# Early-batch router logits computed transposed with the gate as stationary operand, and the step schedule and scratch buffers that go with it

A Trainium2 kernel in raw Bass, reviewed for correctness before it was run.

## The reference

~~~python
import numpy as np
import jax
import jax.numpy as jnp
def _softmax(x, axis=-1):
    return jax.nn.softmax(x, axis=axis)
def _gelu(x):
    return jax.nn.gelu(x, approximate=True)
def _silu(x):
    return jax.nn.silu(x)
def _sigmoid(x):
    return jax.nn.sigmoid(x)
def _layernorm(x, axis=-1, eps=1e-05):
    m = jnp.mean(x, axis=axis, keepdims=True)
    v = jnp.var(x, axis=axis, keepdims=True)
    return (x - m) / jnp.sqrt(v + eps)
def _scatter_add(tgt, idx, src, axis=0):
    return tgt.at[idx].add(src)
def _segment_sum(src, seg, n):
    return jax.ops.segment_sum(src, seg, n)
kernel_name = 'mk_xattn_ffn_d1_seqx_r4_b57ee9'
def setup_inputs(seed: int=0):
    np.random.seed(seed)
    _w = jnp.asarray
    def _rec_inputs():
        import jax
        import jax.numpy as jnp
        _rk = jax.random.key(seed)
        x = -0.0002928 + 1 * jax.random.normal(jax.random.fold_in(_rk, 1), (32, 256, 256), jnp.float32)
        _lenS = 256 - jax.random.randint(jax.random.fold_in(_rk, 7), (32,), 0, max(1, 256 // 4) + 1, jnp.int32)
        _lenS2 = 256 - jax.random.randint(jax.random.fold_in(_rk, 8), (32,), 0, max(1, 256 // 4) + 1, jnp.int32)
        _ctx_1024P = jax.random.normal(jax.random.fold_in(_rk, 11), (32, 16, 256), jnp.float32)
        _ctx_1024c = jax.random.dirichlet(jax.random.fold_in(_rk, 511), 0.3 * jnp.ones((16,), jnp.float32), (32, 256))
        _ctx_1024t = jnp.einsum('bsk,bkd->bsd', _ctx_1024c, _ctx_1024P)
        _ctx_1024t = _ctx_1024t * jax.lax.rsqrt(jnp.mean(jnp.square(_ctx_1024t)) + 1e-12) * 0.953939
        ctx_1024 = -1.39393e-06 + 0.999914 * (_ctx_1024t + 0.3 * jax.random.normal(jax.random.fold_in(_rk, 611), (32, 256, 256), jnp.float32))
        fside_Bx1xSxS2_0 = -4.48278e-06 + 1.00019 * jax.random.normal(jax.random.fold_in(_rk, 12), (32, 1, 256, 256), jnp.float32)
        return (x, ctx_1024, fside_Bx1xSxS2_0)
    x, ctx_1024, fside_Bx1xSxS2_0 = _rec_inputs()
    def _L0_xattn_setup():
        import jax, jax.numpy as jnp
        import numpy as np
        B, S, D_FF = (2, 512, 256)
        NUM_HEADS, D_KV = (16, 64)
        INNER = NUM_HEADS * D_KV
        key = jax.random.key(seed)
        ks = jax.random.split(key, 8)
        scale = 1.0 / np.sqrt(D_FF)
        return {'q': jax.random.normal(ks[0], (B, S, D_FF), jnp.float32), 'k': jax.random.normal(ks[1], (B, S, D_FF), jnp.float32), 'v': jax.random.normal(ks[2], (B, S, D_FF), jnp.float32), 'attn_mask': jax.random.normal(ks[3], (B, 1, S, S), jnp.float32), 'Wq': jax.random.normal(ks[4], (INNER, D_FF), jnp.float32) * scale, 'Wk': jax.random.normal(ks[5], (INNER, D_FF), jnp.float32) * scale, 'Wv': jax.random.normal(ks[6], (INNER, D_FF), jnp.float32) * scale, 'Wo': jax.random.normal(ks[7], (D_FF, INNER), jnp.float32) * scale, 'num_heads': NUM_HEADS}
    _L0_xattn_all = _L0_xattn_setup()
    _L0_xattn_in = {k: v for k, v in _L0_xattn_all.items() if k in ('Wq', 'Wk', 'Wv', 'Wo')}
    del _L0_xattn_all
    def _L0_ffn_setup():
        import jax, jax.numpy as jnp
        import numpy as np
        from jax import lax
        DIM = 256
        INTER = 128
        N_EXPERTS = 16
        TOPK = 4
        ROUTE_SCALE = 2.5
        VOCAB = 8000
        def _silu_and_mul(gu):
            gate, up = jnp.split(gu, 2, axis=-1)
            return jax.nn.silu(gate) * up
        key = jax.random.key(seed)
        ks = jax.random.split(key, 8)
        x = jax.random.normal(ks[0], (2, 128, DIM), dtype=jnp.float32)
        input_ids = jax.random.randint(ks[1], (2, 128), 0, VOCAB)
        s = 0.02
        gate_w = jax.random.normal(ks[2], (N_EXPERTS, DIM), dtype=jnp.float32) * s
        gate_b = jax.random.normal(ks[3], (N_EXPERTS,), dtype=jnp.float32) * s
        w13 = jax.random.normal(ks[4], (N_EXPERTS, 2 * INTER, DIM), dtype=jnp.float32) * s
        w2 = jax.random.normal(ks[5], (N_EXPERTS, DIM, INTER), dtype=jnp.float32) * s
        w13_s = jax.random.normal(ks[6], (2 * INTER, DIM), dtype=jnp.float32) * s
        w2_s = jax.random.normal(ks[7], (DIM, INTER), dtype=jnp.float32) * s
        return {'x': x, 'input_ids': input_ids, 'gate_w': gate_w, 'gate_b': gate_b, 'w13': w13, 'w2': w2, 'w13_s': w13_s, 'w2_s': w2_s}
    _L0_ffn_all = _L0_ffn_setup()
    _L0_ffn_in = {k: v for k, v in _L0_ffn_all.items() if k in ('input_ids', 'gate_w', 'gate_b', 'w13', 'w2', 'w13_s', 'w2_s')}
    del _L0_ffn_all
    return {'x': x, 'ctx_1024': ctx_1024, 'fside_Bx1xSxS2_0': fside_Bx1xSxS2_0, 'L0_xattn_Wq': _L0_xattn_in['Wq'], 'L0_xattn_Wk': _L0_xattn_in['Wk'], 'L0_xattn_Wv': _L0_xattn_in['Wv'], 'L0_xattn_Wo': _L0_xattn_in['Wo'], 'L0_ffn_input_ids': _L0_ffn_in['input_ids'], 'L0_ffn_gate_w': _L0_ffn_in['gate_w'], 'L0_ffn_gate_b': _L0_ffn_in['gate_b'], 'L0_ffn_w13': _L0_ffn_in['w13'], 'L0_ffn_w2': _L0_ffn_in['w2'], 'L0_ffn_w13_s': _L0_ffn_in['w13_s'], 'L0_ffn_w2_s': _L0_ffn_in['w2_s']}
def reference(x, ctx_1024, fside_Bx1xSxS2_0, L0_xattn_Wq, L0_xattn_Wk, L0_xattn_Wv, L0_xattn_Wo, L0_ffn_input_ids, L0_ffn_gate_w, L0_ffn_gate_b, L0_ffn_w13, L0_ffn_w2, L0_ffn_w13_s, L0_ffn_w2_s):
    import jax
    import jax.numpy as jnp
    def _L0_xattn_ref(q, k, v, attn_mask, Wq, Wk, Wv, Wo, num_heads):
        import jax, jax.numpy as jnp
        import numpy as np
        B, S, D_FF = (2, 512, 256)
        NUM_HEADS, D_KV = (16, 64)
        INNER = NUM_HEADS * D_KV
        b, s, _ = q.shape
        def proj_heads(x, W):
            y = jnp.einsum('bsd,ed->bse', x, W)
            return y.reshape(b, s, num_heads, -1).transpose(0, 2, 1, 3)
        qh = proj_heads(q, Wq)
        kh = proj_heads(k, Wk)
        vh = proj_heads(v, Wv)
        scores = jnp.einsum('bhqd,bhkd->bhqk', qh, kh) + attn_mask
        probs = jax.nn.softmax(scores, axis=-1)
        ctx = jnp.einsum('bhqk,bhkd->bhqd', probs, vh)
        ctx = ctx.transpose(0, 2, 1, 3).reshape(b, s, -1)
        return jnp.einsum('bse,de->bsd', ctx, Wo)
    def _L0_ffn_ref(x, input_ids, gate_w, gate_b, w13, w2, w13_s, w2_s):
        import jax, jax.numpy as jnp
        import numpy as np
        from jax import lax
        DIM = 256
        INTER = 128
        N_EXPERTS = 16
        TOPK = 4
        ROUTE_SCALE = 2.5
        VOCAB = 8000
        def _silu_and_mul(gu):
            gate, up = jnp.split(gu, 2, axis=-1)
            return jax.nn.silu(gate) * up
        B, S, D = x.shape
        xt = x.reshape(-1, D)
        T = xt.shape[0]
        scores = jax.nn.sigmoid(xt.astype(jnp.float32) @ gate_w.T)
        biased = scores + gate_b
        _, idx = lax.top_k(biased, TOPK)
        w = jnp.take_along_axis(scores, idx, axis=-1)
        w = w / jnp.sum(w, axis=-1, keepdims=True)
        w = w * ROUTE_SCALE
        comb = jnp.zeros((T, N_EXPERTS), jnp.float32)
        comb = comb.at[jnp.arange(T)[:, None], idx].add(w)
        comb = comb.astype(x.dtype)
        def expert_body(y, args):
            w13_e, w2_e, c_e = args
            h = _silu_and_mul(xt @ w13_e.T)
            return (y + c_e[:, None] * (h @ w2_e.T), None)
        y, _ = lax.scan(expert_body, jnp.zeros_like(xt), (w13, w2, comb.T))
        y = y + _silu_and_mul(xt @ w13_s.T) @ w2_s.T
        return y.astype(x.dtype).reshape(B, S, D)
    x = x + _L0_xattn_ref(_layernorm(x, axis=-1), ctx_1024, ctx_1024, fside_Bx1xSxS2_0, L0_xattn_Wq, L0_xattn_Wk, L0_xattn_Wv, L0_xattn_Wo, 16)
    x = x + _L0_ffn_ref(_layernorm(x, axis=-1), L0_ffn_input_ids, L0_ffn_gate_w, L0_ffn_gate_b, L0_ffn_w13, L0_ffn_w2, L0_ffn_w13_s, L0_ffn_w2_s)
    return x
_drawn_inputs = setup_inputs
def setup_inputs(seed=0):
    import zlib
    import numpy as np
    out = dict(_drawn_inputs(seed))
    spreads = {}
    factors = {'L0_ffn_gate_w': 8.0,
     'L0_ffn_gate_b': 8.0,
     'L0_ffn_w13': 8.0,
     'L0_ffn_w2': 8.0,
     'L0_ffn_w13_s': 8.0,
     'L0_ffn_w2_s': 8.0}
    for name, (base, spread) in spreads.items():
        noise = np.random.default_rng([zlib.crc32(name.encode()), seed]).standard_normal(out[name].shape)
        drawn = base * np.exp(spread * noise) if base else spread * noise
        out[name] = jnp.asarray(drawn.astype(out[name].dtype))
    for name, factor in factors.items():
        out[name] = (out[name] * factor).astype(out[name].dtype)
    return out
~~~

## The kernel before

This version passed the check below.

Parts that the change does not touch are left out, as marked.

~~~python
from contextlib import ExitStack
import concourse.bass as bass
from concourse import mybir
F32 = mybir.dt.float32
F32R = mybir.dt.float32r
U32 = mybir.dt.uint32
I32 = mybir.dt.int32
BF16 = mybir.dt.bfloat16
ALU = mybir.AluOpType
ACT = mybir.ActivationFunctionType
AXX = mybir.AxisListType.X
P = 128
EPS = 1e-5
TOPK = 4
ROUTE_SCALE = 2.5
BIG = 3.0e38
DMA = 16
N_EXPERTS = 16
ATTENTION_WIDTH = 1024
EXPERT_WIDTH = 128
BATCH_TOKENS = 256
BATCH_TILES = BATCH_TOKENS // P
GROUP_BATCHES = (14, 10, 8)
EARLY_GROUPS = 2
GROUPS = len(GROUP_BATCHES)
GROUP_START = [sum(GROUP_BATCHES[:g]) for g in range(GROUPS + 1)]
EARLY = GROUP_START[-1] - 1
SET_BATCHES = 2
SET_TILES = SET_BATCHES * BATCH_TILES
SETS = GROUP_START[-1] // SET_BATCHES
REGION_START = (0, GROUP_BATCHES[0] * BATCH_TILES, 0)
REGION_TILES = (GROUP_BATCHES[0] + GROUP_BATCHES[1]) * BATCH_TILES
CLEAR_ROWS = 2 * P
PAIRS_OF = [((n * BATCH_TOKENS * TOPK + N_EXPERTS * (P - 1)) // P + 1) // 2 for n in GROUP_BATCHES]
ROUND_TO_TILE = float(P * 2 ** 23)
QUAD_TILES = 4
ROUND_DOWN_TILE = 1.5 * P * 2 ** 23
ROUND_DOWN_QUAD = 1.5 * QUAD_TILES * P * 2 ** 23
# ... lines 39 to 55 left out
class Shared:
    def __init__(self, ctx, nc, B, S, D, n_exp):
        def sb(name, shape, dt=F32):
            return ctx.enter_context(nc.sbuf_tensor(name, shape, dt))
        def sem(name):
            return ctx.enter_context(nc.semaphore(name))
# ... lines 62 to 98 left out
        self.sorted_rows = [nc.dram_tensor(f"sorted_rows{g}", [2 * PAIRS_OF[g] * P, D], F32, kind="Internal").ap()
                            for g in range(GROUPS)]
        self.xn_rows = nc.dram_tensor("xn_rows", [EARLY, S, D], F32, kind="Internal").ap()
# ... lines 102 to 118 left out
class Router:
    def __init__(self, ctx, nc, shared):
        def sb(what, shape, dt=F32):
            return ctx.enter_context(nc.sbuf_tensor("r_" + what, shape, dt))
        def sem(what):
            return ctx.enter_context(nc.semaphore("r_" + what))
# ... lines 125 to 130 left out
        self.onehot = sb("onehot", [P, REGION_TILES, TOPK, N_EXPERTS], BF16)
        self.mask = sb("mask", [P, REGION_TILES, N_EXPERTS], BF16)
        self.halves = sb("halves", [P, SET_TILES, 2, N_EXPERTS], BF16)
        self.prod = sb("prod", [P, SET_TILES, TOPK, N_EXPERTS])
        self.places, self.taken = sb("places", [P, most, TOPK]), sb("taken", [P, SET_TILES, TOPK])
        self.wsum, self.wrec = sb("wsum", [P, SET_TILES]), sb("wrec", [P, SET_TILES])
        self.pos = sb("pos", [P, most + 1, N_EXPERTS])
        self.over, self.need = sb("over", [P, N_EXPERTS]), sb("need", [P, N_EXPERTS])
        self.scan = [sb(f"scan{n}", [P, N_EXPERTS]) for n in range(2)]
        self.before = sb("before", [P, N_EXPERTS])
        self.done, self.passed = sb("done", [P, N_EXPERTS]), sb("passed", [P, 1])
        self.s_exp, self.s_mask = sem("exp"), sem("mask")
        self.s_weight, self.s_ended, self.s_slot = sem("weight"), sem("ended"), sem("slot")
        self.s_chain = sem("chain")
        self.chained = 0
    def chain(self, ins):
        self.chained += 1
        ins.then_inc(self.s_chain, 1)
    def chain_here(self, dve):
        dve.wait_ge(self.s_chain, self.chained)
    def region(self, tile):
        g = sum(tile >= start * BATCH_TILES for start in GROUP_START[1:GROUPS])
        return REGION_START[g] + tile - GROUP_START[g] * BATCH_TILES
    def tiles(self, g):
        return GROUP_BATCHES[g] * BATCH_TILES
    def group_region(self, g):
        return slice(REGION_START[g], REGION_START[g] + self.tiles(g))
    def exponentials(self, act, s):
        sc = self.sc[s % 2]
        act.activation(sc[:, :, :], sc[:, :, :], ACT.Exp, scale=-1.0).then_inc(self.s_exp, 1)
    SET_STEPS = 15
    def choose(self, dve, s, k):
# ... lines 163 to 203 left out
        else:
            dve.scalar_tensor_tensor(self.shared.weight[:, SET_TILES * s:SET_TILES * (s + 1), :], self.taken[:, :, :], ROUTE_SCALE,
                                     self.wrec[:, :].unsqueeze(2).broadcast_to([P, SET_TILES, TOPK]), ALU.mult,
                                     ALU.mult).then_inc(self.s_weight, 1)
    def ranks(self, pe, g, ps):
        n, at = self.tiles(g), REGION_START[g]
        pe.wait_ge(self.s_mask, GROUP_START[g + 1] // SET_BATCHES)
        if g == 0:
            pe.wait_ge(self.shared.s_tri, 1)
# ... lines 213 to 221 left out
        return last
    def keep_ranks(self, dve, g, ps):
        n = self.tiles(g)
        self.chain_here(dve)
        return dve.tensor_copy(self.pos[:, 0:n + 1, :], ps[:, 0:(n + 1) * N_EXPERTS].rearrange("p (t e) -> p t e", e=N_EXPERTS))
    PLACE_STEPS = 8
# ... lines 228 to 231 left out
    def place(self, dve, g, k):
# ... lines 233 to 250 left out
        elif k == 6:
            self.chain(dve.reduce_sum(self.passed[:, :], self.done[:, :], AXX))
            self.chain_here(dve)
            dve.tensor_scalar(self.shared.ended[:, g:g + 1], self.passed[:, :], float(N_EXPERTS - 1), None, ALU.min).then_inc(
                self.s_ended, 1)
        elif k == 7:
# ... lines 257 to 294 left out
def emit_attention(nc, shared, ident_dram, gate_wT, gate_b, iota, x, ctxT, mask, wqT, wkT, wvT, woT, x2, w13_sT, w2_sT, w13T, w2T):
    B, S, D = x.shape
    INNER = wqT.shape[1]
    DH = 64
    H = INNER // DH
    NT = S // P
    NK = D // P
    NP = H // 2
    NE = INNER // P
    G = B * H
    EXP_LAG, T_LAG, PV_LAG, SUM_LAG = 1, 3, 4, 5
    E_RING, PT_RING, QK_RING = 5, 3, 3
    QK_LEAD = QK_RING - 1
    CM_STEP, CS_STEP = 1, 3
    BN_STEPS, AG_STEP, XN_STEPS, XT_STEP = (0, 2), 4, (6, 8), 9
    V_STEPS = (12 - H, 13 - H, 4, 5)
    WO_STEPS = (14, H, H + 6, H + 8)
    BN2_STEPS, AG2_STEP, XN2_STEP, XN_OUT_STEP, RT_STEP, LG_STEP = (10, 11), 12, 13, 0, 2, 7
    router = shared.router
    SET_FROM = [(SET_BATCHES * s + SET_BATCHES + 1) * H + LG_STEP + 1 for s in range(SETS - 1)]
    RANK_STEP = 10
    RANKS_AT = [(GROUP_START[g + 1] + 2) * H + RANK_STEP for g in range(EARLY_GROUPS)]
    SCATTER_STEPS = 1.5
    scatter_at, step = {}, 0.0
    for b in range(GROUP_START[EARLY_GROUPS]):
        g = sum(b >= start for start in GROUP_START[1:GROUPS])
        step = max(step, RANKS_AT[g] + 1 + router.place_steps(g))
        if step + SCATTER_STEPS * BATCH_TILES * TOPK >= G:
            break
# ... lines 324 to 330 left out
    SHARED_STEP = G - H + V_STEPS[-1] + 3
    WEIGHTS_STEP = G - 4
    clear_after = [(g, n) for g in range(GROUPS) for n in range(2 * PAIRS_OF[g] * P // CLEAR_ROWS)]
    FIRST_CLEAR = 3
    with ExitStack() as ctx:
        def sb(name, shape, dt=F32):
            return ctx.enter_context(nc.sbuf_tensor(name, shape, dt))
        def sem(name):
            return ctx.enter_context(nc.semaphore(name))
# ... lines 340 to 345 left out
        CW = NT * S
# ... lines 347 to 350 left out
        EC = CW // D
        chunks += [(woT[c * P:(c + EC) * P, :].rearrange("(k p) n -> p k n", p=P), [part[:, c:c + EC, :] for part in wo])
                   for c in range(0, NE, EC)]
        W_V, W_O = 3 * NK * INNER // CW, len(chunks)
        HALF = W_V // 2
        K_HERE, Q_HERE, V_HERE = ([half_at * HALF + NK * n for half_at in range(2)] for n in (1, 2, 3))
        LATER_STEPS, WO_FROM = 3, 5
# ... lines 358 to 367 left out
        xn = shared.rows.tile(2)
        xnT = [pair_of(f"xnT{i}", [P, NK, S]) for i in range(2)]
        cT = [pair_of(f"cT{i}", [P, NK, S]) for i in range(2)]
        V = sb("V", [P, NT, NP, 4, DH], F32R)
        att = pair_of("att", [P, NE, S])
        att_sum = [sb(f"att_sum{i}", [P, S]) for i in range(2)]
        K_HI, Q_HI, K_LO, Q_LO = range(4)
# ... lines 375 to 378 left out
        E = [sb(f"E{i}", [P, NT, S]) for i in range(E_RING)]
        PT = [pair_of(f"PT{i}", [P, NT, S]) for i in range(PT_RING)]
# ... lines 381 to 389 left out
        rinv = sb("rinv", [P, E_RING, NT])
        st6 = sb("st6", [P, NT, 6])
        mv = sb("mv", [P, NT, 2])
        veps = sb("veps", [P, NT])
        rstd = sb("rstd", [P, NT])
        mhalf = sb("mhalf", [P, NT])
        xn2 = shared.rows.tiles[:2]
        xrT = pair_of("xrT", [P, NK, S])
        sv = Ring(sb, sem, "sv", 2, [P, NT, D], F32)
        gate = sb("gate_parts", [P, NK, 2 * N_EXPERTS], F32R)
        rowcol = sb("rowcol", [P, P])
        st62, mv2 = sb("st62", [P, NT, 6]), sb("mv2", [P, NT, 2])
        veps2, rstd2 = sb("veps2", [P, NT]), sb("rstd2", [P, NT])
        s_bn2, s_agg2, s_veps2, s_rstd2, s_xn2 = (sem(n) for n in ("s_bn2", "s_agg2", "s_veps2", "s_rstd2", "s_xn2"))
        s_gatehi, s_gatelo, s_iota, s_ones = (sem(n) for n in ("s_gatehi", "s_gatelo", "s_iota", "s_ones"))
        pj = [ctx.enter_context(nc.psum_tensor(f"pj{i}", [P, 512], F32)) for i in range(2)]
        pS = [ctx.enter_context(nc.psum_tensor(f"pS{i}", [P, NT, S], F32)) for i in range(2)]
        pT = [ctx.enter_context(nc.psum_tensor(f"pT{i}", [P, NT, S], F32)) for i in range(2)]
        pV = [ctx.enter_context(nc.psum_tensor(f"pV{i}", [P, 512], F32)) for i in range(2)]
        s_whi, s_wlo = sem("s_whi"), sem("s_wlo")
        s_olo, s_small, s_sum = sem("s_olo"), sem("s_small"), sem("s_sum")
# ... lines 411 to 423 left out
        FIRST = -1
        for what in [("xT", 0)] + [(kind, pair) for kind in "kq" for pair in range(QK_LEAD)]:
            use(FIRST, what)
        for g in range(G - H + WO_STEPS[-1] + 1):
            b, h = divmod(g, H)
            if g < G and g // 2 + QK_LEAD < G // 2:
                use(g, ("kq"[g % 2], g // 2 + QK_LEAD))
            for part, at in enumerate(WO_STEPS):
                n, late = divmod(g - at, H)
                if late == 0 and 0 <= n < B:
                    use(g, ("wo", n, part))
            if h == XT_STEP and b + 1 < B:
                use(g, ("xT", b + 1))
            if h == RT_STEP and 0 <= b - 2 < EARLY:
                use(g, ("rT", b - 2))
            if h == LG_STEP and 0 <= b - 2 < EARLY:
                use(g, ("lg", b - 2))
            for c in range(EARLY_GROUPS):
                if g == RANKS_AT[c]:
                    use(g, ("rk", c))
            for part, at in enumerate(V_STEPS):
                n, late = divmod(g - at, H)
                if late == 0 and n < B and (n or at >= 0):
                    use(g, ("v", n, part))
                if g == part and at < 0:
                    use(g, ("v", 0, part))
        steps = range(max(uses) + 1)
        def start_up(weight, part):
            first = uses[FIRST]
            for i in range(K_HERE[0]):
# ... lines 454 to 461 left out
        WO_LAST = 2 * NT - 1
# ... lines 463 to 471 left out
        def _(sp):
            def load_x(n):
                if n < B:
                    if n >= x_in.size:
                        sp.wait_ge(s_x2out[n % x_in.size], DMA * (n // x_in.size))
                        sp.wait_ge(s_xn2, NT * (min(n - x_in.size, EARLY - 1) + 1))
                    sp.dma_start(x_in.tile(n)[:, :, :], x[n].rearrange("(p t) d -> p t d", p=P)).then_inc(x_in.sem(n), DMA)
            def load_context(n):
                if n < B:
                    if n >= c_in.size:
                        sp.wait_ge(s_clo, n - c_in.size + 1)
                    elif n:
                        sp.wait_ge(s_wlo, ways.index(c_in.tile(n)) + 1)
                    sp.dma_start(c_in.tile(n)[:, :, :], ctxT[n].rearrange("(p k) s -> p k s", p=P)).then_inc(c_in.sem(n), DMA)
            def load_mask(n):
                if n < B:
                    if n >= 2:
                        sp.wait_ge(s_max, H * (n - 1))
                    elif n:
                        sp.wait_ge(s_wlo, ways.index(m_in.tile(n)) + 1)
                    sp.dma_start(m_in.tile(n)[:, :, :], mask[n, 0].rearrange("(p t) s -> p t s", p=P)).then_inc(m_in.sem(n), DMA)
# ... lines 493 to 500 left out
            def stack(pair):
                src, to = qk_sp[qk_buf(pair)], qk_st[pair % 2]
                sp.wait_ge(s_pjfree, number[("q", pair)] + 1)
                if pair == 0:
                    sp.wait_ge(s_qkz, 4)
# ... lines 506 to 511 left out
            def store(b):
                sp.wait_ge(s_pjfree, number[("wo", b, WO_LAST)] + 1)
                sp.dma_start(x2[b].rearrange("(p t) d -> p t d", p=P), x_in.tile(b)[:, :, :]).then_inc(
                    s_x2out[b % x_in.size], DMA)
            def clear_sorted(g, n):
# ... lines 517 to 519 left out
                zeros = f32(qk_st[0][half(1), 0, K_LO, :])
                sp.dma_start(to[n], zeros.unsqueeze(1).broadcast_to([DH, CLEAR_ROWS // DH, D])).then_inc(shared.s_zero[g], DMA)
            def store_normed(b):
                sp.wait_ge(s_xn2, NT * (b + 1))
                sp.dma_start(shared.xn_rows[b].rearrange("(p t) d -> p t d", p=P), xn2[b % 2][:, :, :]).then_inc(
                    shared.s_xnout[b % 2], DMA)
            def load_normed(b):
# ... lines 527 to 529 left out
                sp.dma_start(sv.tile(b)[:, :, :], shared.xn_rows[b].rearrange("(p t) d -> p t d", p=P)).then_inc(sv.sem(b), DMA)
            load_x(0)
            load_context(0)
            sp.dma_start(ident[:, :], ident_dram).then_inc(shared.s_ident, DMA)
            for i in range(Q_HERE[0]):
                load_weights(i)
# ... lines 536 to 540 left out
            sp.wait_ge(s_wlo, ways.index(x_in.tile(1)) + 1)
            load_x(1)
            for i in range(W_V, W_V + 2):
                load_weights(i)
            sp.dma_start(shared.gate[:, :, :], gate_wT.rearrange("(k p) e -> p k e", p=P)).then_inc(shared.s_gate, DMA)
            sp.dma_start(shared.gate_b[:, :], gate_b.partition_broadcast(P)).then_inc(shared.s_gate, DMA)
            sp.dma_start(shared.iota[:, :], iota).then_inc(shared.s_gate, DMA)
            for g in steps:
# ... lines 549 to 563 left out
                if g == SHARED_STEP - 6:
                    sp.wait_ge(s_clo, B)
                    for m, source in ((0, w13_sT.rearrange("(k p) n -> p k n", p=P)), (1, w2_sT)):
                        to = c_in.tiles[m][:, 0, :] if m else c_in.tiles[m][:, :, :]
                        sp.dma_start(to, source).then_inc(shared.s_sw, DMA)
                    sp.wait_ge(s_pj, number[("xT", B - 1)] + 1)
                    sp.dma_start(xn[:, :, :], shared.xn_rows[0].rearrange("(p t) d -> p t d", p=P)).then_inc(shared.s_first_rows, DMA)
                if g == WEIGHTS_STEP - 4:
                    sp.wait_ge(s_pj, number[("v", B - 1, 2 * NT - 1)] + 1)
                    for n in range(2):
                        shared.load_weights(sp, n, w13T, w2T)
                if 0 <= g - WEIGHTS_STEP < 4:
                    sp.wait_ge(s_pj, number[("q", B * NP - 1)] + 1)
                    for n in range(2 * (g - WEIGHTS_STEP) + 2, 2 * (g - WEIGHTS_STEP) + 4):
                        shared.load_weights(sp, n, w13T, w2T)
# ... lines 579 to 585 left out
        def _(pool):
# ... lines 587 to 598 left out
            def split_context(b):
                if b >= 2:
                    pool.wait_ge(s_pj, max(number[("k", b * NP - NP - 1)], number[("v", b - 2, 2 * NT - 1)]) + 1)
                c_in.wait(pool, b)
                hi, lo = cT[b % 2]
                pool.tensor_copy(hi[:, :, :], c_in.tile(b)[:, :, :]).then_inc(s_chi, 1)
                pool.wait_ge(s_chi, b + 1)
                pool.tensor_tensor(lo[:, :, :], c_in.tile(b)[:, :, :], f32(hi[:, :, :]), ALU.subtract).then_inc(s_clo, 1)
            def att_lo(pair):
                pool.wait_ge(s_atthi, pair + 1)
                j = pair % NP
                pool.tensor_tensor(att[1][:, j, :], att_sum[pair % 2][:, :], f32(att[0][:, j, :]), ALU.subtract).then_inc(s_attlo, 1)
            def inverse_std(b):
                pool.wait_ge(s_agg, b + 1)
# ... lines 613 to 620 left out
            def apply_norm2(b):
                pool.wait_ge(s_rstd2, b + 1)
                if b >= 2:
                    pool.wait_ge(shared.s_xnout[b % 2], DMA * (b // 2))
                    pool.wait_ge(s_pj, number[("rT", b - 2)] + 1)
                for t in range(NT):
                    pool.tensor_scalar(xn2[b % 2][:, t, :], x_in.tile(b)[:, t, :], mv2[:, t, 0:1], rstd2[:, t:t + 1],
                                       ALU.subtract, ALU.mult).then_inc(s_xn2, 1)
            def scatter(b, t, j):
                g = sum(b >= start for start in GROUP_START[1:GROUPS])
                if t + j == 0:
                    if b == GROUP_START[g]:
                        pool.wait_ge(router.s_slot, g + 1)
                        pool.wait_ge(shared.s_zero[g], DMA * (2 * PAIRS_OF[g] * P // CLEAR_ROWS))
                    sv.wait(pool, b)
                pool.indirect_dma_start(
                    out=shared.sorted_rows[g], out_offset=bass.IndirectOffsetOnAxis(ap=shared.slot[:, b * NT + t, j:j + 1], axis=0),
                    in_=sv.tile(b)[:, t, :], in_offset=None).then_inc(shared.s_scat[g][b % 2], DMA)
            inverse_std(0)
            split_context(0)
            for g in range(G):
                b, h = divmod(g, H)
                if wo_weight(g) is not None:
                    i = wo_weight(g)
                    hi, lo = chunks[i][1]
                    pool.wait_ge(s_whi, i + 1)
                    pool.tensor_tensor(lo, staged(i), f32(hi), ALU.subtract).then_inc(s_olo, 1)
                n = g - SUM_LAG
                if n >= 0 and n % 2:
# ... lines 650 to 669 left out
        def _(pe):
            def bank(what):
                n = number[what]
                if n >= 2:
                    pe.wait_ge(s_pjfree, n - 1)
                return pj[n % 2]
            def fill(what):
# ... lines 677 to 685 left out
                    pe.wait_ge(s_xn2, NT * (n + 1))
                    for t in range(NT):
                        for k in range(NK):
                            last = pe.transpose(ps[:, k * S + t * P:k * S + (t + 1) * P],
                                                xn2[n % 2][:, t, k * P:(k + 1) * P], ident[:, :])
                elif kind == "lg":
                    if n == 0:
                        pe.wait_ge(s_gatelo, 1)
                    pe.wait_ge(s_pjfree, number[("rT", n)] + 1)
                    for t in range(NT):
                        for k in range(NK):
                            for part in range(2):
                                last = pe.matmul(ps[:, t * 2 * N_EXPERTS:(t + 1) * 2 * N_EXPERTS],
                                                 xrT[part][:, k, t * P:(t + 1) * P], gate[:, k, :],
                                                 start=k + part == 0, stop=k == NK - 1 and part == 1)
                elif kind == "rk":
                    last = router.ranks(pe, n, ps)
                elif kind == "v":
                    pe.wait_ge(s_clo, n + 1)
                    half_at, t = divmod(what[2], NT)
                    if n == 0 and t == 0:
                        pe.wait_ge(s_wlo, V_HERE[half_at])
                    for k in range(NK):
                        last = split_products(
                            pe, ps[:, :], [c[:, k, t * P:(t + 1) * P] for c in cT[n % 2]],
                            [w[:, k, half_at * 512:(half_at + 1) * 512] for w in wv], k == 0, k == NK - 1)
                elif kind == "q":
                    b, j = divmod(n, NP)
                    if b == 0 and j % (NP // 2) == 0:
                        pe.wait_ge(s_wlo, Q_HERE[2 * j // NP])
                    pe.wait_ge(s_pjfree, number[("xT", b)] + 1)
                    for k in range(NK):
                        last = split_products(
# ... lines 719 to 729 left out
                else:
# ... lines 731 to 734 left out
                    for k in range(first, end):
                        pe.wait_ge(s_attlo, n * NP + k + 1)
                        last = split_products(pe, ps[:, 0:D], [a[:, k, t * P:(t + 1) * P] for a in att],
                                              [w[:, k, :] for w in wo], k == first, k == end - 1)
                last.then_inc(s_pj, 1)
            def scores(g):
                pair, a = divmod(g, 2)
                plain, stacked = qk_sp[qk_buf(pair)], qk_st[pair % 2]
# ... lines 743 to 759 left out
            def values(g):
# ... lines 761 to 763 left out
                if a == 0 and j % (NP // 2) == 0:
                    pe.wait_ge(s_pjfree, number[("v", b, NT - 1 if j == 0 else 2 * NT - 1)] + 1)
                if g >= 2:
                    pe.wait_ge(s_sum, g - 1)
# ... lines 768 to 787 left out
                for what in todo[2:]:
                    fill(what)
        @block.scalar
        def _(act):
            def weight_hi(i):
                act.wait_ge(s_stage[i], DMA)
                act.activation(chunks[i][1][0], staged(i), ACT.Copy).then_inc(s_whi, 1)
            def hi_part(what):
                kind, n = what[0], what[1]
                if kind in ("wo", "lg", "rk"):
                    return
                act.wait_ge(s_pj, number[what] + 1)
                ps = pj[number[what] % 2]
                if kind == "xT":
                    if n >= 2:
                        act.wait_ge(s_pj, number[("q", (n - 1) * NP - 1)] + 1)
                    last = act.activation(xnT[n % 2][0][:, :, :], ps[:, :].rearrange("p (k s) -> p k s", k=NK), ACT.Copy)
                elif kind == "rT":
                    if n:
                        act.wait_ge(s_pj, number[("lg", n - 1)] + 1)
                    last = act.activation(xrT[0][:, :, :], ps[:, :].rearrange("p (k s) -> p k s", k=NK), ACT.Copy)
                elif kind == "v":
# ... lines 810 to 821 left out
            for g in steps:
# ... lines 823 to 837 left out
                if 0 <= n < G:
                    pair, a = divmod(n, 2)
                    act.wait_ge(s_PV, n + 1)
                    if pair >= 2:
                        act.wait_ge(s_attlo, pair - 1)
                    act.activation(att_sum[pair % 2][half(a), :], pV[n % 2][half(1 - a), 0:S], ACT.Copy).then_inc(s_small, 1)
                todo = uses.get(g, ())
                for what in todo[:1]:
                    hi_part(what)
                m = g - T_LAG
                if 0 <= m < G:
                    act.wait_ge(s_T, m + 1)
                    if m >= PT_RING:
                        act.wait_ge(s_PV, m - PT_RING + 1)
                    act.activation(PT[m % PT_RING][0][:, :, :], pT[m % 2][:, :, :], ACT.Copy).then_inc(s_pthi, 1)
                for what in todo[1:]:
                    hi_part(what)
                if 0 <= n < G and n % 2:
                    pair = n // 2
                    b, j = divmod(pair, NP)
                    act.wait_ge(s_sum, n + 1)
                    if b and j % (NP // 2) == 0:
                        act.wait_ge(s_pj, number[("wo", b - 1, NT - 1 if j == 0 else WO_LAST)] + 1)
                    act.activation(att[0][:, j, :], att_sum[pair % 2][:, :], ACT.Copy).then_inc(s_atthi, 1)
                if g == H:
                    act.wait_ge(shared.s_gate, 3 * DMA)
                    act.activation(gate[:, :, 0:N_EXPERTS], shared.gate[:, :, :], ACT.Copy).then_inc(s_gatehi, 1)
                if g == SHARED_STEP:
                    act.wait_ge(s_pj, number[("v", B - 1, 2 * NT - 1)] + 1)
                    act.wait_ge(shared.s_sw, 2 * DMA)
                    act.activation(shared.sw13[0][:, :, 0:2 * EXPERT_WIDTH], c_in.tiles[0][:, :, :], ACT.Copy)
                    act.activation(shared.sw13[0][:, :, 2 * EXPERT_WIDTH:], shared.gate[:, :, :], ACT.Copy)
                    act.activation(shared.sw2[0], c_in.tiles[1][:, 0, :], ACT.Copy).then_inc(shared.s_swhi, 1)
                if g in SET_FROM:
                    t = SET_FROM.index(g)
                    act.wait_ge(s_pjfree, number[("lg", SET_BATCHES * (t + 1) - 1)] + 1)
                    router.exponentials(act, t)
            act.activation(shared.warm[:, :], shared.gate_b[:, 0:1], ACT.Silu)
        @block.vector
        def _(dve):
            his = [0]
            def statistics(b, t):
                if t == 0:
                    x_in.wait(dve, b)
                dve.bn_stats(st6[:, t, :], x_in.tile(b)[:, t, :]).then_inc(s_bn, 1)
# ... lines 883 to 887 left out
            def apply_norm(b, t):
                if t == 0:
                    dve.wait_ge(s_rstd, b + 1)
                    if b:
                        dve.wait_ge(s_pj, number[("xT", b - 1)] + 1)
                dve.tensor_scalar(xn[:, t, :], x_in.tile(b)[:, t, :], mv[:, t, 0:1], rstd[:, t:t + 1],
                                  ALU.subtract, ALU.mult).then_inc(s_xn, 1)
            def statistics2(b, t):
                dve.wait_ge(s_pjfree, number[("wo", b, NT + t)] + 1)
                if b and t == 0:
                    dve.wait_ge(s_xn2, NT * b)
                dve.bn_stats(st62[:, t, :], x_in.tile(b)[:, t, :]).then_inc(s_bn2, 1)
            def aggregate2(b):
                dve.wait_ge(s_bn2, NT * (b + 1))
                for t in range(NT):
                    last = dve.bn_aggr(mv2[:, t, :], st62[:, t, :])
                last.then_inc(s_agg2, 1)
            def lo_part(what):
                kind, n = what[0], what[1]
                ps = pj[number[what] % 2]
                if kind == "lg":
                    dve.wait_ge(s_pj, number[what] + 1)
                    logits, at = n // SET_BATCHES, n % SET_BATCHES * NT
                    scores = dve.reduce_sum(router.sc[logits % 2][:, at:at + NT, :],
                                            ps[:, 0:NT * 2 * N_EXPERTS].rearrange("p (t i e) -> p t e i", t=NT, i=2), AXX)
                    scores.then_inc(s_pjfree, 1)
                    return
                if kind == "rk":
                    dve.wait_ge(s_pj, number[what] + 1)
                    router.keep_ranks(dve, n, ps).then_inc(s_pjfree, 1)
                    return
                if kind == "wo":
                    dve.wait_ge(s_pj, number[what] + 1)
                    half_at, t = divmod(what[2], NT)
                    if half_at:
                        dve.wait_ge(s_pjfree, number[("wo", n, t)] + 1)
                    xt = x_in.tile(n)[:, t, :]
                    last = dve.tensor_tensor(xt, ps[:, 0:D], xt, ALU.add)
                    last.then_inc(s_pjfree, 1)
                    return
                his[0] += 1
# ... lines 929 to 940 left out
                else:
                    plain = qk_sp[qk_buf(n)]
                    hi, lo = (K_HI, K_LO) if kind == "k" else (Q_HI, Q_LO)
                    last = dve.tensor_tensor(plain[:, lo, :], ps[:, 0:S], f32(plain[:, hi, :]), ALU.subtract)
                last.then_inc(s_pjfree, 1)
            def inverse_sums(g):
                r = g % E_RING
# ... lines 948 to 951 left out
            def weight_lo(i):
                hi, lo = chunks[i][1]
                dve.wait_ge(s_whi, i + 1)
                dve.tensor_tensor(lo, staged(i), f32(hi), ALU.subtract).then_inc(s_wlo, 1)
            for t in range(NT):
                statistics(0, t)
# ... lines 958 to 961 left out
            for g in steps:
                b, h = divmod(g, H)
                if 0 <= g < G:
# ... lines 965 to 972 left out
                    for t in range(NT):
                        last = dve.tensor_tensor_reduce(
                            out=E[r][:, t, :], in0=pS[g % 2][:, t, :], in1=m_in.tile(b)[:, t, :], scale=-1.0,
# ... lines 976 to 988 left out
                if 0 <= g - T_LAG < G:
                    n = g - T_LAG
                    dve.wait_ge(s_pthi, n + 1)
                    hi, lo = PT[n % PT_RING]
                    dve.tensor_tensor(lo[:, :, :], pT[n % 2][:, :, :], f32(hi[:, :, :]), ALU.subtract).then_inc(s_ptlo, 1)
                for what in todo[1:]:
                    lo_part(what)
# ... lines 996 to 1002 left out
                    if h in XN_STEPS:
                        apply_norm(b + 1, XN_STEPS.index(h))
                if 0 <= b - 1 < EARLY:
                    if h in BN2_STEPS:
                        statistics2(b - 1, BN2_STEPS.index(h))
                    if h == AG2_STEP:
                        aggregate2(b - 1)
                if g == H:
                    dve.wait_ge(s_gatehi, 1)
                    dve.tensor_tensor(gate[:, :, N_EXPERTS:2 * N_EXPERTS], shared.gate[:, :, :], f32(gate[:, :, 0:N_EXPERTS]),
                                      ALU.subtract).then_inc(s_gatelo, 1)
                    dve.wait_ge(s_iota, 2)
                    dve.tensor_scalar(shared.tri[:, :], rowcol[:, :], 0.0, None, ALU.is_gt).then_inc(shared.s_tri, 1)
                if g == SHARED_STEP + 1:
                    dve.wait_ge(shared.s_swhi, 1)
                    for at, source in ((slice(0, 2 * EXPERT_WIDTH), c_in.tiles[0]), (slice(2 * EXPERT_WIDTH, None), shared.gate)):
                        dve.tensor_tensor(shared.sw13[1][:, :, at], source[:, :, :], f32(shared.sw13[0][:, :, at]), ALU.subtract)
                    dve.tensor_tensor(shared.sw2[1], c_in.tiles[1][:, 0, :], f32(shared.sw2[0]), ALU.subtract).then_inc(shared.s_swlo, 1)
                for t, start in enumerate(SET_FROM):
                    if start < g <= start + router.SET_STEPS:
                        router.choose(dve, t, g - start - 1)
                for c in range(EARLY_GROUPS):
                    if RANKS_AT[c] < g <= RANKS_AT[c] + router.place_steps(c):
                        if g == RANKS_AT[c] + 1:
                            dve.wait_ge(s_pjfree, number[("rk", c)] + 1)
                        router.place(dve, c, g - RANKS_AT[c] - 1)
def count_of(kind, units):
    return sum(u[0] == kind for u in units)
def expert_phase(nc, shared, x2, comb_dram, w13T, w2T, w13_sT, w2_sT, out):
    emit_attention(nc, shared, *shared.attention_operands, w13_sT, w2_sT, w13T, w2T)
    B, S, D = x2.shape
    N_EXP = w13T.shape[0]
    INTER = w2T.shape[1]
    NT, NK = S // P, D // P
    H1 = 2 * INTER
    LAST = B - 1
    router = shared.router
    assert B == GROUP_START[-1] and N_EXP == N_EXPERTS and S == BATCH_TOKENS and EARLY == LAST
    PARKED, LATE_AT = [0, 1, 2, LAST], 5
# ... lines 1042 to 1046 left out
    SCATTER_FROM = 11
    COMBINE = 4
    TILE_STEPS, LANDED = 1.82, 7
# ... lines 1050 to 1062 left out
    joined = [b for b in range(first_tail, B) if b not in PARKED]
    while waiting or joined:
        i = len(units)
        if joined and gather_of[joined[0] * NT] <= i + 3:
# ... lines 1067 to 1072 left out
    U = len(units)
# ... lines 1074 to 1078 left out
    PARK, AFTER, SUM = "park", "after", "sum"
# ... lines 1080 to 1098 left out
    SUM_TILES, NACC = 3, 7
    STEPS = range(-6, max(stores_at) + 1)
# ... lines 1101 to 1107 left out
    SET = SETS - 1
    LATE_GROUP = GROUPS - 1
    CHOOSE_AT = LATE_AT + 1
    RANKS_AT = CHOOSE_AT + 9
    PLACE_AT = RANKS_AT + 1
    scattered = shared.scattered_before
    BATCH_STEPS = 4
# ... lines 1115 to 1138 left out
    with ExitStack() as ctx:
        def sb(name, shape, dt=F32):
            return ctx.enter_context(nc.sbuf_tensor(name, shape, dt))
        def sem(name):
            return ctx.enter_context(nc.semaphore(name))
# ... lines 1144 to 1146 left out
        expert_rows = [nc.dram_tensor(f"expert_rows{g}", [2 * PAIRS_OF[g] * P, D], F32, kind="Internal").ap()
# ... lines 1148 to 1152 left out
        x_ln = [shared.rows.tile(2), sb("x_ln3", [P, NT, D])] + [shared.rows.tile(n) for n in range(2)]
        NLN = len(x_ln)
# ... lines 1155 to 1172 left out
        NXG = 3
# ... lines 1174 to 1177 left out
        NXT, NGA = len(xT), len(gate_act)
        hT = [pair_of(f"ehT{n}", [P, NT, P]) for n in range(2)] + [shared.hidden_third]
        NHT = len(hT)
        NYS = 3
        YS_BLOCK = 4
# ... lines 1183 to 1185 left out
        NCB = 4
# ... lines 1187 to 1194 left out
        pT = [ctx.enter_context(nc.psum_tensor(f"epT{n}", [P, NK, S], F32)) for n in range(2)]
        pG = [ctx.enter_context(nc.psum_tensor(f"epG{n}", [P, NT, H1], F32)) for n in range(2)]
        pH = ctx.enter_context(nc.psum_tensor("epH", [P, 512], F32))
        pY = [ctx.enter_context(nc.psum_tensor(f"epY{n}", [P, NT, D], F32)) for n in range(2)]
        pR = ctx.enter_context(nc.psum_tensor("epR", [P, 512], F32))
# ... lines 1200 to 1202 left out
        VARIANCE, INVERSE, SHIFT, NORMED = 1, 2, 3, 4
# ... lines 1204 to 1235 left out
        def up_part(i):
            return pG[worked(i) % 2][:, :, INTER:H1] if is_sorted(i) else pG[worked(i) % 2][:, 1, :].rearrange("p (t q) -> p t q", t=NT)
        def split13(e, part):
            return w13[part][:, e, :, :]
        def split2(e, part):
            return w2[part][:, e, :]
        def dense_use(b):
# ... lines 1243 to 1247 left out
        def _(sp):
# ... lines 1249 to 1311 left out
            def spread_experts(g):
                sp.wait_ge(router.s_ended, g + 1)
                sp.dma_start(expert_of[0:1, 2 * first_c[g]:2 * first_c[g + 1]], shared.ended[0:2 * PAIRS_OF[g], g:g + 1]).then_inc(s_et[g], DMA)
            for i in STEPS:
# ... lines 1316 to 1338 left out
        def _(pool):
# ... lines 1340 to 1344 left out
            def split_second(e):
                shared.weights_here(pool, e)
                pool.tensor_copy(split2(e, 0), shared.raw_weights(e)[1]).then_inc(s_w2hi, 1)
                pool.wait_ge(s_w2hi, e + 1)
                pool.tensor_tensor(split2(e, 1), shared.raw_weights(e)[1], f32(split2(e, 0)), ALU.subtract).then_inc(s_w2lo, 1)
            def keep_pace(i):
                if worked(i - 4):
                    pool.wait_ge(s_y, worked(i - 4))
            def scatter(b, t, j):
                g = sum(b >= start for start in GROUP_START[1:GROUPS])
                n = b - scattered
                if t + j == 0:
                    if b == GROUP_START[g]:
                        pool.wait_ge(router.s_slot, g + 1)
                        pool.wait_ge(shared.s_zero[g], DMA * (2 * PAIRS_OF[g] * P // CLEAR_ROWS))
                    if b == LAST:
# ... lines 1361 to 1396 left out
        def _(pe):
# ... lines 1398 to 1484 left out
            for i in STEPS:
# ... lines 1486 to 1493 left out
                if i == RANKS_AT:
                    router.ranks(pe, LATE_GROUP, pR).then_inc(s_rank, 1)
        @block.scalar
        def _(act):
            def weight_hi(e):
                shared.weights_here(act, e)
                a = shared.raw_weights(e)[0]
                act.activation(split13(e, 0), a, ACT.Copy).then_inc(s_whi, 1)
            def x_hi(i):
                w = worked(i)
# ... lines 1504 to 1506 left out
                elif w == NXT - 1:
                    act.wait_ge(s_w13lo, 1)
                act.activation(xT[w % NXT][0][:, :, :], pT[w % 2][:, :, :], ACT.Copy).then_inc(s_xhi, 1)
            def gate_silu(i):
                w = worked(i)
# ... lines 1512 to 1514 left out
            def keep_logits(i):
                w = worked(i)
                act.wait_ge(s_GU, w + 1)
                act.activation(router.sc[SET % 2][:, NT:2 * NT, :], pR[:, 0:NT * N_EXP].rearrange("p (t e) -> p t e", t=NT), ACT.Copy).then_inc(s_lg, 1)
            def hidden_hi(i):
                w = worked(i)
# ... lines 1521 to 1664 left out
def program(nc, ins, out):
    B, S, D = ins["x"].shape
    n_exp = ins["gate_wT"].shape[1]
    x2 = nc.dram_tensor("x_plus_attention", [B, S, D], F32, kind="Internal").ap()
    comb = nc.dram_tensor("combination_weights", [B, n_exp, S], F32, kind="Internal").ap()
# ... lines 1670 to 1674 left out
def kernel(**inputs):
# ... lines 1676 to 1693 left out
    ins = {n: nc.dram_tensor(f"in_{n}", a.shape, mybir.dt.from_np(a.dtype), kind="ExternalInput").ap()
           for n, a in arrays.items()}
    out = nc.dram_tensor("out", arrays["x"].shape, F32, kind="ExternalOutput").ap()
# ... lines 1697 to 1700 left out
~~~

## The change

The router logits of the early batches now use the gate as the stationary operand, copied four times across 128 columns, with the normalised tokens streaming past as 256 columns. This replaces several matmuls that each produced only 32 columns. Each token tile's 32 logit rows are copied into its own 32-partition quadrant of `lgT`. One PE transpose per set of four tiles then brings them back to token-major form, where one reduction adds the high and low gate parts. The set schedule moves to follow the new `lt` step, and `rowcol`, `scan[0]` and `over` are reused to pay for the larger gate tile.

~~~diff
--- before.py
+++ after.py
@@ -136,10 +136,10 @@
         self.wsum, self.wrec = sb("wsum", [P, SET_TILES]), sb("wrec", [P, SET_TILES])
         self.pos = sb("pos", [P, most + 1, N_EXPERTS])
         self.over, self.need = sb("over", [P, N_EXPERTS]), sb("need", [P, N_EXPERTS])
         self.scan = [sb(f"scan{n}", [P, N_EXPERTS]) for n in range(2)]
-        self.before = sb("before", [P, N_EXPERTS])
-        self.done, self.passed = sb("done", [P, N_EXPERTS]), sb("passed", [P, 1])
+        self.before = self.scan[0]
+        self.done, self.passed = self.over, sb("passed", [P, 1])
         self.s_exp, self.s_mask = sem("exp"), sem("mask")
         self.s_weight, self.s_ended, self.s_slot = sem("weight"), sem("ended"), sem("slot")
         self.s_chain = sem("chain")
         self.chained = 0
@@ -308,11 +308,12 @@
     CM_STEP, CS_STEP = 1, 3
     BN_STEPS, AG_STEP, XN_STEPS, XT_STEP = (0, 2), 4, (6, 8), 9
     V_STEPS = (12 - H, 13 - H, 4, 5)
     WO_STEPS = (14, H, H + 6, H + 8)
-    BN2_STEPS, AG2_STEP, XN2_STEP, XN_OUT_STEP, RT_STEP, LG_STEP = (10, 11), 12, 13, 0, 2, 7
+    BN2_STEPS, AG2_STEP, XN2_STEP, XN_OUT_STEP, RT_STEP, LG_STEP, LT_STEP = (10, 11), 12, 13, 0, 2, 7, 10
+    END_STEPS = 2
     router = shared.router
-    SET_FROM = [(SET_BATCHES * s + SET_BATCHES + 1) * H + LG_STEP + 1 for s in range(SETS - 1)]
+    SET_FROM = [(SET_BATCHES * s + SET_BATCHES + 1) * H + LT_STEP + 1 for s in range(SETS - 1)]
     RANK_STEP = 10
     RANKS_AT = [(GROUP_START[g + 1] + 2) * H + RANK_STEP for g in range(EARLY_GROUPS)]
     SCATTER_STEPS = 1.5
     scatter_at, step = {}, 0.0
@@ -395,10 +396,13 @@
         mhalf = sb("mhalf", [P, NT])
         xn2 = shared.rows.tiles[:2]
         xrT = pair_of("xrT", [P, NK, S])
         sv = Ring(sb, sem, "sv", 2, [P, NT, D], F32)
-        gate = sb("gate_parts", [P, NK, 2 * N_EXPERTS], F32R)
+        COPIES = P // (2 * N_EXPERTS)
+        gate = sb("gate_parts", [P, NK, COPIES, 2 * N_EXPERTS], F32R)
         rowcol = sb("rowcol", [P, P])
+        lgT = rowcol
+        assert COPIES == SET_TILES
         st62, mv2 = sb("st62", [P, NT, 6]), sb("mv2", [P, NT, 2])
         veps2, rstd2 = sb("veps2", [P, NT]), sb("rstd2", [P, NT])
         s_bn2, s_agg2, s_veps2, s_rstd2, s_xn2 = (sem(n) for n in ("s_bn2", "s_agg2", "s_veps2", "s_rstd2", "s_xn2"))
         s_gatehi, s_gatelo, s_iota, s_ones = (sem(n) for n in ("s_gatehi", "s_gatelo", "s_iota", "s_ones"))
@@ -435,10 +439,13 @@
             if h == XT_STEP and b + 1 < B:
                 use(g, ("xT", b + 1))
             if h == RT_STEP and 0 <= b - 2 < EARLY:
                 use(g, ("rT", b - 2))
-            if h == LG_STEP and 0 <= b - 2 < EARLY:
+            ends = b - 2 == EARLY - 1
+            if 0 <= b - 2 < EARLY and h == LG_STEP - (END_STEPS if ends else 0):
                 use(g, ("lg", b - 2))
+            if 0 <= b - 2 < EARLY and h == (LT_STEP - END_STEPS - 1 if ends else LT_STEP) and ((b - 2) % SET_BATCHES == SET_BATCHES - 1 or ends):
+                use(g, ("lt", (b - 2) // SET_BATCHES))
             for c in range(EARLY_GROUPS):
                 if g == RANKS_AT[c]:
                     use(g, ("rk", c))
             for part, at in enumerate(V_STEPS):
@@ -691,14 +698,15 @@
                 elif kind == "lg":
                     if n == 0:
                         pe.wait_ge(s_gatelo, 1)
                     pe.wait_ge(s_pjfree, number[("rT", n)] + 1)
-                    for t in range(NT):
-                        for k in range(NK):
-                            for part in range(2):
-                                last = pe.matmul(ps[:, t * 2 * N_EXPERTS:(t + 1) * 2 * N_EXPERTS],
-                                                 xrT[part][:, k, t * P:(t + 1) * P], gate[:, k, :],
-                                                 start=k + part == 0, stop=k == NK - 1 and part == 1)
+                    for k in range(NK):
+                        for part in range(2):
+                            last = pe.matmul(ps[:, 0:S], gate[:, k, :, :].rearrange("p c n -> p (c n)"), xrT[part][:, k, :],
+                                             start=k + part == 0, stop=k == NK - 1 and part == 1)
+                elif kind == "lt":
+                    pe.wait_ge(s_pjfree, number[("lg", min((n + 1) * SET_BATCHES, EARLY) - 1)] + 1)
+                    last = pe.transpose(ps[:, 0:P], lgT[:, :], ident[:, :])
                 elif kind == "rk":
                     last = router.ranks(pe, n, ps)
                 elif kind == "v":
                     pe.wait_ge(s_clo, n + 1)
@@ -793,9 +801,9 @@
                 act.wait_ge(s_stage[i], DMA)
                 act.activation(chunks[i][1][0], staged(i), ACT.Copy).then_inc(s_whi, 1)
             def hi_part(what):
                 kind, n = what[0], what[1]
-                if kind in ("wo", "lg", "rk"):
+                if kind in ("wo", "lg", "lt", "rk"):
                     return
                 act.wait_ge(s_pj, number[what] + 1)
                 ps = pj[number[what] % 2]
                 if kind == "xT":
@@ -860,18 +868,19 @@
                         act.wait_ge(s_pj, number[("wo", b - 1, NT - 1 if j == 0 else WO_LAST)] + 1)
                     act.activation(att[0][:, j, :], att_sum[pair % 2][:, :], ACT.Copy).then_inc(s_atthi, 1)
                 if g == H:
                     act.wait_ge(shared.s_gate, 3 * DMA)
-                    act.activation(gate[:, :, 0:N_EXPERTS], shared.gate[:, :, :], ACT.Copy).then_inc(s_gatehi, 1)
+                    act.activation(gate[:, :, :, 0:N_EXPERTS], shared.gate[:, :, :].unsqueeze(2).broadcast_to([P, NK, COPIES, N_EXPERTS]),
+                                   ACT.Copy).then_inc(s_gatehi, 1)
                 if g == SHARED_STEP:
                     act.wait_ge(s_pj, number[("v", B - 1, 2 * NT - 1)] + 1)
                     act.wait_ge(shared.s_sw, 2 * DMA)
                     act.activation(shared.sw13[0][:, :, 0:2 * EXPERT_WIDTH], c_in.tiles[0][:, :, :], ACT.Copy)
                     act.activation(shared.sw13[0][:, :, 2 * EXPERT_WIDTH:], shared.gate[:, :, :], ACT.Copy)
                     act.activation(shared.sw2[0], c_in.tiles[1][:, 0, :], ACT.Copy).then_inc(shared.s_swhi, 1)
                 if g in SET_FROM:
                     t = SET_FROM.index(g)
-                    act.wait_ge(s_pjfree, number[("lg", SET_BATCHES * (t + 1) - 1)] + 1)
+                    act.wait_ge(s_pjfree, number[("lt", t)] + 1)
                     router.exponentials(act, t)
             act.activation(shared.warm[:, :], shared.gate_b[:, 0:1], ACT.Silu)
         @block.vector
         def _(dve):
@@ -906,12 +915,21 @@
                 kind, n = what[0], what[1]
                 ps = pj[number[what] % 2]
                 if kind == "lg":
                     dve.wait_ge(s_pj, number[what] + 1)
-                    logits, at = n // SET_BATCHES, n % SET_BATCHES * NT
-                    scores = dve.reduce_sum(router.sc[logits % 2][:, at:at + NT, :],
-                                            ps[:, 0:NT * 2 * N_EXPERTS].rearrange("p (t i e) -> p t e i", t=NT, i=2), AXX)
-                    scores.then_inc(s_pjfree, 1)
+                    turn, at = divmod(n, SET_BATCHES)
+                    if at == 0 and turn:
+                        dve.wait_ge(s_pj, number[("lt", turn - 1)] + 1)
+                    for t in range(NT):
+                        mine = slice((at * NT + t) * 2 * N_EXPERTS, (at * NT + t + 1) * 2 * N_EXPERTS)
+                        last = dve.tensor_copy(lgT[mine, :], ps[mine, t * P:(t + 1) * P])
+                    last.then_inc(s_pjfree, 1)
+                    return
+                if kind == "lt":
+                    dve.wait_ge(s_pj, number[what] + 1)
+                    tiles = min(SET_BATCHES, EARLY - n * SET_BATCHES) * NT
+                    dve.reduce_sum(router.sc[n % 2][:, 0:tiles, :],
+                                   ps[:, 0:tiles * 2 * N_EXPERTS].rearrange("p (t i e) -> p t e i", t=tiles, i=2), AXX).then_inc(s_pjfree, 1)
                     return
                 if kind == "rk":
                     dve.wait_ge(s_pj, number[what] + 1)
                     router.keep_ranks(dve, n, ps).then_inc(s_pjfree, 1)
@@ -1008,10 +1026,13 @@
                     if h == AG2_STEP:
                         aggregate2(b - 1)
                 if g == H:
                     dve.wait_ge(s_gatehi, 1)
-                    dve.tensor_tensor(gate[:, :, N_EXPERTS:2 * N_EXPERTS], shared.gate[:, :, :], f32(gate[:, :, 0:N_EXPERTS]),
-                                      ALU.subtract).then_inc(s_gatelo, 1)
+                    for k in range(NK):
+                        last = dve.tensor_tensor(gate[:, k, :, N_EXPERTS:2 * N_EXPERTS],
+                                                 shared.gate[:, k, :].unsqueeze(1).broadcast_to([P, COPIES, N_EXPERTS]),
+                                                 f32(gate[:, k, :, 0:N_EXPERTS]), ALU.subtract)
+                    last.then_inc(s_gatelo, 1)
                     dve.wait_ge(s_iota, 2)
                     dve.tensor_scalar(shared.tri[:, :], rowcol[:, :], 0.0, None, ALU.is_gt).then_inc(shared.s_tri, 1)
                 if g == SHARED_STEP + 1:
                     dve.wait_ge(shared.s_swhi, 1)
~~~

## The check

The check is the build for the chip, then a run in the instruction-level simulator with its race detector on. The run must end, and the outputs must be finite and agree with the reference within bounds. The ways it can end:

A. it passes
B. a data race: two accesses to the same memory (SBUF, PSUM or DRAM) that nothing orders, a PSUM bank conflict among them
C. a semaphore race: a wait that different increments can meet, or an increment or clear that is not ordered with a wait and can change what the wait sees
D. deadlock or hang: instructions wait on each other for ever, whether the build finds the cycle, the simulator stops, or the run times out
E. NaN or inf turns up in an output or on the way
F. wrong values: finite, but they differ from the reference by more than the check allows
G. a read of memory that was never written or still holds another tile's data, or an access out of bounds
H. the build refuses the kernel: no space, an operand or instruction that the hardware rules do not allow, or a check of the builder such as low-precision accumulation
I. the chip stops the program with an error

## The review, before the run

**Layout.** `COPIES` = 128/32 = 4 = `SET_TILES`. Stationary column `c*32+n` becomes output partition `c*32+n`. `mine` selects quadrant `at*NT+t` and columns `t*P:(t+1)*P`. After the transpose, column `tile*32 + i*16 + e` matches `"p (t i e) -> p t e i"`. Safe.

**PSUM.** `ps[:, 0:S]` is 256 fp32, within one bank. There is one accumulation group with one `start`. Copies start at partitions 0/32/64/96. Safe.

**`pj` ring.** Every use, `lt` included, increments `s_pjfree` exactly once. `hi_part` skips `lt`. Safe.

**`lgT`.**
- PE reads it after the last `lg` of the set has incremented `s_pjfree`.
- DVE overwrites it only after `dve.wait_ge(s_pj, number[("lt", turn - 1)] + 1)`.
- The earlier use as `rowcol` ends when DVE builds `tri` at step 16; the first `lg` write is at step 39.
- The short last set transposes 64 stale but written rows, and `tiles` = 2 ignores them. Safe.

**`sc`.** `exponentials` waits for `number[("lt", t)] + 1`. Set n-2 finishes choosing long before `lt` n rewrites the same buffer. Safe.

**Gate parts.** The ACT copy fills all four copies. DVE subtracts per `k`, and the last instruction increments `s_gatelo`. Safe.

**Aliases.** `before = scan[0]` and `done = over` hold if the four doubling steps end in `scan[1]` and `over` is dead once `need` exists. Those lines are hidden, but the chain semaphore orders DVE steps. Moderate trust. SBUF grows by 768 bytes for `gate` and gives back 128, so space is a smaller risk.

**Ranks.** Set 6 starts at 15·16+11 = 251, so its choose steps run 252..266, and `RANKS_AT[0]` = 266. DVE handles `rk` before that step's `choose`, so `s_mask` must come before k = 14. The visible last branch gives only the weight, so the mask comes in an earlier one. Probably safe.

**End of schedule: least trust.**
- H = 16 and G = 512.
- Uses are generated for `range(G - H + WO_STEPS[-1] + 1)` = range(521). The last key is the output projection at 31·16+24 = 520, and `steps = range(max(uses) + 1)` ends at 520.
- `END_STEPS` moves the last batch's `lg` and `lt` to 517 and 519, which fit.
- It does nothing for set 14. There `SET_FROM[14]` = 31·16 + 10 + 1 = 507.
- DVE calls `choose` only when `start < g <= start + router.SET_STEPS`, so this set needs steps 508..522.
- Steps 521 and 522 do not exist. k = 13 and k = 14 of set 14 are never emitted.
- Before the change the start was 504 and the last step 519, inside the loop.
- No code follows the DVE loop to finish the set. The expert phase sets `SET = SETS - 1`, which is set 15 only.

k = 14 is the final `else` branch. It writes `shared.weight[:, 56:60, :]` and does `.then_inc(self.s_weight, 1)`. The attention phase therefore ends with `s_weight` at 14 instead of 15. Set 15 in the expert phase lifts it only to 15, where 16 is expected.

A combine that waits for all sets, or for the late group in the manner of `GROUP_START[g + 1] // SET_BATCHES`, wants 16 and never proceeds. Stores and buffer releases then stop behind it. With per-set waits, set 15's increment would satisfy set 14's wait. Batches 28 and 29 would then read never-written weights (NaN) before the wait for 16 hangs. The hidden combine wait decides which shows first. A missing increment makes a hang the likelier one.

Chances: A 5%, B 4%, C 3%, D 52%, E 14%, F 3%, G 10%, H 8%, I 1%.

Forecast: D

## The result

The version read memory that it had not written, or went out of bounds.

~~~text
RuntimeError: Attempt to read data for sbuf tensor weight (id: 14) accessed memory that's uninitialized
~~~

## The repair

A later version passed the same check. Against the failing version:

~~~diff
--- before.py
+++ after.py
@@ -303,20 +303,19 @@
     NE = INNER // P
     G = B * H
     EXP_LAG, T_LAG, PV_LAG, SUM_LAG = 1, 3, 4, 5
     E_RING, PT_RING, QK_RING = 5, 3, 3
     QK_LEAD = QK_RING - 1
     CM_STEP, CS_STEP = 1, 3
     BN_STEPS, AG_STEP, XN_STEPS, XT_STEP = (0, 2), 4, (6, 8), 9
     V_STEPS = (12 - H, 13 - H, 4, 5)
     WO_STEPS = (14, H, H + 6, H + 8)
-    BN2_STEPS, AG2_STEP, XN2_STEP, XN_OUT_STEP, RT_STEP, LG_STEP, LT_STEP = (10, 11), 12, 13, 0, 2, 7, 10
-    END_STEPS = 2
+    BN2_STEPS, AG2_STEP, XN2_STEP, XN_OUT_STEP, RT_STEP, LG_STEP, LT_STEP = (10, 11), 12, 13, 0, 2, 5, 7
     router = shared.router
     SET_FROM = [(SET_BATCHES * s + SET_BATCHES + 1) * H + LT_STEP + 1 for s in range(SETS - 1)]
     RANK_STEP = 10
     RANKS_AT = [(GROUP_START[g + 1] + 2) * H + RANK_STEP for g in range(EARLY_GROUPS)]
     SCATTER_STEPS = 1.5
     scatter_at, step = {}, 0.0
     for b in range(GROUP_START[EARLY_GROUPS]):
         g = sum(b >= start for start in GROUP_START[1:GROUPS])
         step = max(step, RANKS_AT[g] + 1 + router.place_steps(g))
@@ -435,21 +434,21 @@
             for part, at in enumerate(WO_STEPS):
                 n, late = divmod(g - at, H)
                 if late == 0 and 0 <= n < B:
                     use(g, ("wo", n, part))
             if h == XT_STEP and b + 1 < B:
                 use(g, ("xT", b + 1))
             if h == RT_STEP and 0 <= b - 2 < EARLY:
                 use(g, ("rT", b - 2))
             ends = b - 2 == EARLY - 1
-            if 0 <= b - 2 < EARLY and h == LG_STEP - (END_STEPS if ends else 0):
+            if 0 <= b - 2 < EARLY and h == LG_STEP:
                 use(g, ("lg", b - 2))
-            if 0 <= b - 2 < EARLY and h == (LT_STEP - END_STEPS - 1 if ends else LT_STEP) and ((b - 2) % SET_BATCHES == SET_BATCHES - 1 or ends):
+            if 0 <= b - 2 < EARLY and h == LT_STEP and ((b - 2) % SET_BATCHES == SET_BATCHES - 1 or ends):
                 use(g, ("lt", (b - 2) // SET_BATCHES))
             for c in range(EARLY_GROUPS):
                 if g == RANKS_AT[c]:
                     use(g, ("rk", c))
             for part, at in enumerate(V_STEPS):
                 n, late = divmod(g - at, H)
                 if late == 0 and n < B and (n or at >= 0):
                     use(g, ("v", n, part))
                 if g == part and at < 0:
~~~

## Which parts matter

Each of these was run through the same check:

- only the part of the repair at lines 444 to 446 (from `if 0 <= b - 2 < EARLY and h == LG_STEP - (END_STEPS if ends else 0):`) of the failing version: read memory that it had not written, or went out of bounds, as before

## Why

The fault is that the routing work of set 14 now starts too late to finish before the attention loop ends.

With H = 16 and G = 512, uses are generated for `range(G - H + WO_STEPS[-1] + 1)`, that is, steps 0 to 520. The last output projection falls on 31·16 + 24 = 520. `steps = range(max(uses) + 1)` therefore also ends at 520.

The change defines `SET_FROM` with `LT_STEP + 1` where it had `LG_STEP + 1`, and `LT_STEP` is 10. For s = 14 the start moves from 31·16 + 8 = 504 to 31·16 + 11 = 507.

DVE calls `router.choose(dve, t, g - start - 1)` only while `start < g <= start + router.SET_STEPS`, with `SET_STEPS = 15`. Before the change those were steps 505 to 519. After it they are 508 to 522, and steps 521 and 522 do not exist, so k = 13 and k = 14 of set 14 are never emitted.

The last branch of `choose` is the one that writes `self.shared.weight[:, SET_TILES * s:SET_TILES * (s + 1), :]`. For s = 14 that is tiles 56 to 59, which are batches 28 and 29. The printed expert phase takes up only `SET = SETS - 1`, which is set 15, so nothing printed makes up the loss. A later read of those columns gives "Attempt to read data for sbuf tensor weight (id: 14) accessed memory that's uninitialized".

The same branch increments `s_weight`, so the attention phase leaves it at 14 where it used to leave 15. Set 15's increment then lifts it to 15. A reader that waits for 15 in order to use set 14 would be let through by set 15. This fits a read coming before any hang, but the reader and its wait are among the lines left out.

`END_STEPS` does not help. It brings only the last batch's `lg` and `lt` forward, to 517 and 519. Set 14's `lt` stays at 506 and its `choose` steps stay late.

The curing part of the repair is the constants line, with `LG_STEP` at 5 and `LT_STEP` at 7. Set 14's `lt` moves to 503, `SET_FROM[14]` returns to 504, and `choose` again covers 505 to 519. The missing writes and the missing increment are emitted, so this is a cure and does not merely silence the check.

The two edited conditions drop the special case. With the new constants the last batch's `lg` and `lt` land on 517 and 519 without it, exactly where they were. Run alone, those lines failed as before: `SET_FROM` still used 10. They would also place the last `lt` at 522, outside the range. The constants line by itself was not run; as printed it deletes `END_STEPS`, which the old conditions still name, so the two parts belong together.

The repair leaves the rest of the change in place and passed. The transposed matmul, the quadrant copies into `lgT`, the four gate copies and the aliases `before`, `done` and `lgT = rowcol` are therefore not the cause.

The evidence does not settle which instruction made the first bad read, or whether a wait for 16 would have hung the program afterwards.

## On a chip

Yes: the weights of batches 28 and 29 would never be computed on a chip either, so whatever reads them would use leftover bytes and give wrong rows, and any wait for the sixteenth `s_weight` increment would hang. This rests on the code alone; the reading lines are left out and no chip run is shown.

## The review in hindsight

The review named the cause exactly: "Steps 521 and 522 do not exist. k = 13 and k = 14 of set 14 are never emitted." Computing `SET_FROM[14]` = 507 and setting 507 + 15 against the loop's end at 520 was the deciding step. It also saw that `END_STEPS` does nothing for set 14.

It chose another letter, D. The step that went wrong is "A missing increment makes a hang the likelier one." That assumed a wait for 16 would block before anything touched set 14's columns. The combine wait is left out, so it could not be checked. The visible code did show that `s_weight` is one counter for all sets, and `SET = SETS - 1` with `CHOOSE_AT` points to set 15 still adding to it. A wait for set 14's count can therefore be met without set 14's data, as the review itself worked out three sentences earlier.

There is a second slip. The sentence after that one describes a read of "never-written weights (NaN)", yet E was given 14% and G only 10%. A read of memory never written is case G by its own definition, whatever value would follow.

## What to carry to other kernels

When a start offset moves in a step-scheduled kernel, take the last item, add its full number of steps and compare that with the last step the loop emits; trips past the end vanish without an error at that point. A special case for the last batch does not protect the set before it, so work out both. When an increment is dropped from a counter that several producers share, a later producer's increment can satisfy the earlier wait, so a read of unwritten data may come before any hang.
